# A change to a kernel

A Trainium2 kernel in raw Bass. Each change is traced through the code before it is run; then its result is given, and at the end why.

## The inputs

From the reference program:

~~~python
kernel_name = 'mk_gnn_resnorm_d4_gnn_r16_a645b5'
~~~

The reference program's inputs, by name, type and shape:

~~~text
x: float32 [3125, 64]
src: int32 [100000]
dst: int32 [100000]
edge_attr_4: float32 [100000, 4]
edge_type_9: int32 [100000]
node_vec: float32 [3125]
L0_gnn_Wq: float32 [64, 64]
L0_gnn_bq: float32 [64]
L0_gnn_Wk: float32 [64, 64]
L0_gnn_bk: float32 [64]
L0_gnn_Wv: float32 [64, 64]
L0_gnn_bv: float32 [64]
L0_gnn_Wo: float32 [64, 64]
L0_gnn_bo: float32 [64]
L0_gnn_Wf: float32 [64, 64]
L0_gnn_bf: float32 [64]
L0_gnn_gamma: float32 [64]
L0_gnn_beta: float32 [64]
L1_gnn_W: float32 [64, 64]
L1_gnn_We: float32 [3, 64]
L1_gnn_be: float32 [64]
L1_gnn_Wpre: float32 [192, 64]
L1_gnn_bpre: float32 [64]
L1_gnn_Wpost: float32 [832, 64]
L1_gnn_bpost: float32 [64]
L1_gnn_Wih: float32 [64, 192]
L1_gnn_bih: float32 [192]
L1_gnn_Whh: float32 [64, 192]
L1_gnn_bhh: float32 [192]
L2_gnn_W1a: float32 [64, 128]
L2_gnn_b1a: float32 [128]
L2_gnn_W1b: float32 [128, 128]
L2_gnn_b1b: float32 [128]
L2_gnn_W2a: float32 [128, 128]
L2_gnn_b2a: float32 [128]
L2_gnn_W2b: float32 [128, 128]
L2_gnn_b2b: float32 [128]
L2_gnn_Wlin: float32 [128, 64]
L2_gnn_blin: float32 [64]
L3_gnn_weights: float32 [3, 18, 64, 64]
L3_gnn_biases: float32 [3, 18, 64]
~~~

## The kernel

This version passes the check below. Parts that the changes do not touch are left out, as marked.

~~~python
from contextlib import ExitStack, nullcontext
import concourse.bass as bass
from concourse import mybir
F32 = mybir.dt.float32
# ... lines 5 to 10 stand in the diff
P = 128
N, E, C, R = 3125, 100000, 64, 9
NB = 25
NP = NB * P
NV = N // NB
HEADS, HD = 4, 16
SLOTS = 16
# ... lines 18 to 20 left out
ROW = 125
NROW = E // ROW
NSTAGE = 2
# ... lines 24 to 32 stand in the diff
    dram = lambda name, shape, dt=F32: nc.dram_tensor(name, shape, dt, kind="Internal").ap()
    rec_tab = dram("rec_tab", [E + SLOTS, REC], I32)
    tmin_tab = dram("tmin_tab", [NROW])
# ... lines 36 to 44 stand in the diff
    h1_tab = dram("h1_tab", [NP, 2 * C])
    cnt_tab = dram("cnt_tab", [NP, R])
    with ExitStack() as ctx:
        sb = lambda name, shape, dt=F32: ctx.enter_context(nc.sbuf_tensor(name, shape, dt))
        sem = lambda name: ctx.enter_context(nc.semaphore(name))
        arena = sb("arena", [P, 26600])
        def at(off, parts, *shape, dt=F32):
            n = 1
            for s in shape:
                n *= s
            v = arena[0:parts, off:off + n]
            if dt != F32:
                v = v.bitcast(dt)
            if len(shape) == 2:
                v = v.rearrange("p (a b) -> p a b", b=shape[1])
            if len(shape) == 3:
                v = v.rearrange("p (a b c) -> p a b c", b=shape[1], c=shape[2])
            return v
# ... lines 63 to 69 left out
        junk_dve = at(22575, P, NP)
        tminB = at(25775, P, NROW)
# ... lines 72 to 83 stand in the diff
        accS1 = at(17300, P, NB, C)
        accS2 = at(18900, P, NB, C)
        aR = at(20500, P, NB, C)
        mpR = at(22100, P, NB, C)
        sR = at(23700, P, NB, C)
# ... lines 89 to 112 stand in the diff
        ewm = sb("ewm", [P, SLOTS])
        eam = sb("eam", [P, 3, SLOTS])
        score = [sb(f"score{u}", [P, SLOTS, HEADS]) for u in range(2)]
        expd = [sb(f"expd{u}", [P, SLOTS, HEADS]) for u in range(2)]
        red = sb("red", [P, 2 * C + 4])
        eqt = sb("eqt", [P, R, SLOTS])
# ... lines 119 to 128 stand in the diff
        slotI = sb("slotI", [P, SLOTS], I32)
        slotF = sb("slotF", [P, SLOTS])
        relI = sb("relI", [P, R], I32)
        relF = sb("relF", [P, R])
        laneI = sb("laneI", [P, P], I16)
        codeI = sb("codeI", [P, NB * R], I16)
        gI = sb("gI", [P, SP_], I32)
        gF = sb("gF", [P, SP_])
# ... lines 137 to 141 left out
        info = sb("info", [P, NB, 3], I32)
        infoR = sb("infoR", [P, NB, 3], I32)
# ... lines 144 to 152 stand in the diff
        ones = sb("ones", [P, P])
        epsb = sb("epsb", [P, 1])
# ... lines 155 to 174 left out
        tp = ctx.enter_context(nc.psum_tensor("tp", [P, 2, 512], F32))
        mm = ctx.enter_context(nc.psum_tensor("mm", [P, 2, 512], F32))
        l3 = ctx.enter_context(nc.psum_tensor("l3", [P, 3, 512], F32))
        hist = ctx.enter_context(nc.psum_tensor("hist", [P, 512], F32))
# ... lines 179 to 190 left out
        steps_done, steps_out, steps_in = sem("steps_done"), sem("steps_out"), sem("steps_in")
        tp_full, tp_evac = sem("tp_full"), sem("tp_evac")
        mm_full, mm_evac = sem("mm_full"), sem("mm_evac")
        act_q, act_r = sem("act_q"), sem("act_r")
        stage_out = [sem(f"stage_out{k}") for k in range(NSTAGE)]
        stage_ready, own_x_out = sem("stage_ready"), sem("own_x_out")
        we_spread, row_cmp = sem("we_spread"), sem("row_cmp")
        own_in = sem("own_in")
        x1_done, x2_done, wv_done, ab_done, agg_done, out_done = (
            sem(n) for n in ("x1_done", "x2_done", "wv_done", "ab_done", "agg_done", "out_done"))
        b_out, x2_out, h1_done, h1_out = sem("b_out"), sem("x2_out"), sem("h1_done"), sem("h1_out")
        z_done = sem("z_done")
        edge_full = sem("edge_full")
        hist_in, hist_oh, hist_mm, hist_done, hist_out, hist_back = (
            sem(n) for n in ("hist_in", "hist_oh", "hist_mm", "hist_done", "hist_out", "hist_back"))
        cnt_in = sem("cnt_in")
# ... lines 207 to 212 stand in the diff
                self.win_ready = sem(name + "_win_ready")
                self.rec_landed = [sem(f"{name}_rec_landed{u}") for u in range(2)]
                self.rows_landed = [sem(f"{name}_rows_landed{u}") for u in range(2)]
                self.free = sem(name + "_free")
        LOOP0, LOOP1, LOOP2, LOOP3 = (Gather(f"loop{n}") for n in range(4))
# ... lines 218 to 220 left out
        RANK_DVE = 12
        TP_H1 = 8 * len(GROUPS)
# ... lines 223 to 228 stand in the diff
        def bc(ap2, n):
            return ap2.unsqueeze(2).to_broadcast([ap2.shape[0], ap2.shape[1], n])
        def bm(ap2, n):
            return ap2.unsqueeze(1).to_broadcast([ap2.shape[0], n, ap2.shape[1]])
        @block.sync
        def _(sp):
            dma = sp.dma_start
            row = lambda v: v.rearrange("(a n) -> a n", a=1)
            dma(dst_sb, a["dst"].rearrange("(p n) -> p n", p=EP)).then_inc(edges_in, 16)
            dma(src_sb, a["src"].rearrange("(p n) -> p n", p=EP)).then_inc(edges_in, 16)
            dma(typ_sb, a["edge_type_9"].rearrange("(p n) -> p n", p=EP)).then_inc(edges_in, 16)
# ... lines 240 to 243 left out
            sp.wait_ge(tmin_cast, 1)
            dma(tmin_tab.rearrange("(p n) -> p n", p=EP), tmin_small).then_inc(tmin_out, 16)
            sp.wait_ge(tmin_out, 16)
            dma(tminB, row(tmin_tab).to_broadcast([P, NROW])).then_inc(tmin_in, 16)
            sp.wait_ge(rec_built, 1)
            dma(rec_tab[0:E, :].rearrange("(p n) c -> p n c", p=EP), rec_sb).then_inc(rec_out, 16)
            dma(rec_tab[E:, :].rearrange("(a n) c -> a (n c)", a=1), zrow[:].bitcast(I32)).then_inc(rec_out, 16)
            kv_rows = kv_tab.rearrange("(p b) c -> p b c", b=NB)
            own_rows = own_tab.rearrange("(p b) c -> p b c", b=NB)
            dma(own_rows[:, :, 2 * C:], xN[:]).then_inc(own_x_out, 16)
# ... lines 254 to 260 stand in the diff
            dma(start_tab[NP:].rearrange("(a n) -> a n", a=1), totF[0:1, 1:2]).then_inc(start_out, 16)
            sp.wait_ge(start_out, 32)
            dma(S(END_), start_tab[1:].rearrange("(p b) -> p b", b=NB)).then_inc(end_in, 16)
            sp.wait_ge(key_done, 1)
# ... lines 265 to 283 stand in the diff
            pool.iota(slotI[:], pattern=[[1, SLOTS]], base=0, channel_multiplier=0).then_inc(consts, 1)
            pool.iota(relI[:], pattern=[[1, R]], base=0, channel_multiplier=0).then_inc(consts, 1)
            pool.iota(gI[:], pattern=[[1, SP_]], base=0, channel_multiplier=SP_).then_inc(consts, 1)
            pool.iota(laneI[:], pattern=[[1, P]], base=0, channel_multiplier=0,
                      allow_small_or_imprecise_dtypes=True).then_inc(consts, 1)
            pool.iota(codeI[:], pattern=[[1, NB * R]], base=0, channel_multiplier=0,
                      allow_small_or_imprecise_dtypes=True).then_inc(consts, 1)
# ... lines 291 to 297 left out
            pool.affine_select(out=ident[:], in_=ident[:], compare_op=ALU.not_equal, fill=1.0, base=0,
                               pattern=[[-1, P]], channel_multiplier=1).then_inc(consts, 1)
            pool.affine_select(out=triI[:], in_=triI[:], compare_op=ALU.is_gt, fill=1.0, base=0,
                               pattern=[[-1, NB]], channel_multiplier=1).then_inc(consts, 1)
            pool.affine_select(out=triE[:], in_=triE[:], compare_op=ALU.is_ge, fill=1.0, base=0,
                               pattern=[[-1, NB]], channel_multiplier=1).then_inc(consts, 1)
# ... lines 304 to 306 left out
            def scatter(table, index, src, **kw):
                return pool.indirect_dma_start(table, offs(ap=index, axis=0), src, None, **kw)
            pool.wait_ge(row_index, 1)
            dst_rows = a["dst"].rearrange("(t n) -> t n", n=ROW)
            for b in range(NB):
                gather(dstrow[:, b], dst_rows, SI(0)[:, b:b + 1]).then_inc(row_in, 16)
            pool.wait_ge(rank_done, 1)
            for b in range(NB):
                scatter(info_tab, SI(3)[:, b:b + 1], info[:, b]).then_inc(info_out, 16)
            pool.wait_ge(info_in, 16)
            for k in range(NSTAGE):
                pool.wait_ge(stage_out[k], 32 * len(PAIRS[k::NSTAGE]))
            pool.wait_ge(own_x_out, 16)
# ... lines 320 to 332 stand in the diff
                        for s in range(SLOTS // SUB):
                            if s == 2:
                                pool.wait_ge(L.win_ready, 2 * i + u + 2)
                                pool.wait_ge(L.free, 2 * i + u + 2)
                                pool.sem_inc(pool_steps, 1)
                                gather(rec[1 - u][:].rearrange("p s c -> p (s c)"), rec_tab,
                                       win[1 - u][:]).then_inc(L.rec_landed[1 - u], 16)
                            with (pool.If(left >= s * SUB + 1) if s else nullcontext()):
                                for j in range(s * SUB, s * SUB + SUB):
                                    gather(buf[u][:, j], table, rec[u][:, j, 0:1]).then_inc(
# ... lines 343 to 365 stand in the diff
                gather(cntR[:, b, 0], cnt_tab, infoR[:, b, 0:1]).then_inc(cnt_in, 16)
            pool.wait_ge(final_done, 1)
            for b in range(NB):
                scatter(out, infoR[:, b, 0:1], sumL3[:, b], bounds_check=N - 1, oob_is_err=False).then_inc(
# ... lines 370 to 372 left out
        def _(pe):
            ring = {"tp": 0, "mm": 0}
            def transpose_group(aps):
# ... lines 376 to 378 left out
                for j, ap in enumerate(aps):
                    last = pe.transpose(tp[0:ap.shape[1], k % 2, j * P:(j + 1) * P], ap, ident[:])
# ... lines 381 to 386 left out
            def product_group(parts):
# ... lines 388 to 390 left out
                for rows, cols, terms in parts:
                    for t, (l, r) in enumerate(terms):
                        last = pe.matmul(mm[0:rows, k % 2, cols[0]:cols[1]], l, r,
# ... lines 394 to 396 left out
            cols = lambda b: slice(b * P, (b + 1) * P)
# ... lines 398 to 410 left out
            pe.transpose(l3[0:NB, 0, 0:P], S(DEGR_), ident[:]).then_inc(degT_full, 1)
            pe.wait_ge(nit_done, 1)
            pe.matmul(l3[:, 1, 0:NB], bcast[:, 0], triI[:], start=True, stop=True)
# ... lines 414 to 429 stand in the diff
                product_group([(P, (C * j, C * (j + 1)), [(T1[0:C + 1, cols(b)], Wo[:])])
                               for j, b in enumerate(g)])
            pe.wait_ge(x1_done, 1)
            transpose_all(lambda b: x1R[:, b])
            for g in GROUPS:
                product_group([(C, (0, P * len(g)), [(W1[:], T2[0:C, g[0] * P:(g[-1] + 1) * P])])])
            pe.wait_ge(mm_evac, ring["mm"])
# ... lines 437 to 442 stand in the diff
                    transpose_group([agg[:, b, 2 * h:2 * h + 2].rearrange("p a c -> p (a c)") for b in g])
            pe.wait_ge(tp_evac, ring["tp"])
# ... lines 445 to 450 left out
            for pair in PAIRS:
                parts = []
# ... lines 453 to 459 left out
            def mlp(Wa, Wb, src, rows):
# ... lines 461 to 463 left out
                first = ring["mm"] - len(GROUPS)
                for n, g in enumerate(GROUPS):
# ... lines 466 to 474 stand in the diff
                product_group([(P, (C * j, C * (j + 1)), [(hT[:, cols(b)], Wlin[:])]) for j, b in enumerate(g)])
            pe.wait_ge(x3_done, 1)
            transpose_all(lambda b: x1R[:, b])
            for b in range(NB):
                if b:
                    pe.wait_ge(l3_used, b)
                for j in range(3):
                    last = pe.matmul(l3[:, j, 0:6 * C], T1[0:C + 1, cols(b)],
                                     Wrel[:, 6 * j:6 * j + 6].rearrange("k r n -> k (r n)"), start=True, stop=True)
                last.then_inc(l3_full, 1)
        @block.scalar
        def _(act):
            row = lambda v: v.rearrange("(a n) -> a n", a=1)
            ring = {"tp": 0, "mm": 0, "q": 0}
# ... lines 489 to 537 left out
            act.wait_ge(key_in, 16)
            for b in range(RANK_DVE, NB):
# ... lines 540 to 551 stand in the diff
                act.activation(S(STD_), S(VAR_), ACT.Sqrt, bias=epsb[:], scale=1.0 / C).then_inc(act_r, 1)
            std()
# ... lines 554 to 584 left out
        def _(dve):
            ring = {"mm": 0, "q": 0, "stage": 0}
            tt, ts, stt, red_ = dve.tensor_tensor, dve.tensor_scalar, dve.scalar_tensor_tensor, dve.tensor_reduce
            d = dve.drain
            def mm_take(fn):
                k = ring["mm"]
                dve.wait_ge(mm_full, k + 1)
                fn(mm[:, k % 2]).then_inc(mm_evac, 1)
                ring["mm"] = k + 1
            def ask(ins):
                ins.then_inc(act_q, 1)
                ring["q"] += 1
                dve.wait_ge(act_r, ring["q"])
            dve.memset(xN[96:P], 0.0)
            dve.memset(nv[96:P], 0.0)
            dve.memset(T1[C:C + 1], 1.0)
# ... lines 601 to 606 stand in the diff
            d().then_inc(pads_clear, 1)
            dve.wait_ge(consts, NCONST)
            dve.tensor_copy(nodeF[:], nodeI[:])
# ... lines 610 to 615 stand in the diff
            dve.tensor_copy(rec_sb[:, :, 5], typ_sb)
            dve.tensor_copy(rec_sb[:, :, 1:5], attr_sb.bitcast(I32)).then_inc(rec_built, 1)
# ... lines 618 to 641 left out
            dve.tensor_copy(edgeB[:].rearrange("p a c -> p (a c)"), mm[:, ring["mm"] % 2, 0:4 * C])
# ... lines 643 to 668 left out
            dve.wait_ge(rank_act, 1)
# ... lines 670 to 676 stand in the diff
            stt(out=SI(3), in0=SI(4), scalar=float(NB), in1=SI(2), op0=ALU.mult, op1=ALU.add).then_inc(rank_done, 1)
# ... lines 678 to 683 left out
            dve.tensor_copy(S(REM_), S(DEGR_)).then_inc(deg_done, 1)
# ... lines 685 to 691 stand in the diff
            dve.tensor_copy(S(NIT_)[0:NB, 0:1], SI(5)[0:NB, 1:2])
# ... lines 693 to 700 left out
            tt(ind3, bc(gF[:], NB), bm(cum[:, 0], SP_), ALU.is_ge)
            ts(totI[:, 1:2], cum[:, 0, NB - 1:NB], 1.0, None, op0=ALU.add)
# ... lines 703 to 708 stand in the diff
            ts(totI[:, 0:1], totI[:, 0:1], float(HI + 1), None, op0=ALU.max)
            d()
            red_(tabF[:, 1], indw[:, :, 0:NB - 1], X_AXIS, ALU.add)
            d()
# ... lines 713 to 721 stand in the diff
            d()
# ... lines 723 to 728 left out
            stt(out=code, in0=code, scalar=float(R), in1=htyp, op0=ALU.mult, op1=ALU.add)
# ... lines 730 to 736 stand in the diff
            def begin_loop(L):
# ... lines 738 to 744 stand in the diff
                p_ = small[:, PTR_, bass.ds(blk, 1)]
                ts(win[u][:], p_, float(E), None, op0=ALU.min)
                d()
# ... lines 748 to 755 stand in the diff
                ts(mask[:], slotF[:], r_, None, op0=ALU.is_lt)
# ... lines 757 to 759 left out
            def reset_loop():
# ... lines 761 to 775 stand in the diff
                tt(eqt[:], eqt[:], bm(mask[:], R), ALU.mult)
                d()
                red_(redt[:], eqt[:], X_AXIS, ALU.add)
                d()
                t_ = accT[:, bass.ds(blk, 1), :]
                tt(t_, t_, redt[:].unsqueeze(1), ALU.add)
                wait_rows(LOOP0, i, u)
                q_ = ownR[:, bass.ds(blk, 1), 0:C].to_broadcast([P, SLOTS, C])
                tt(prod[:, :, 0:C], G[u][:, :, 0:C], q_, ALU.mult)
                d()
# ... lines 786 to 806 stand in the diff
                d()
                v_ = accV[:, bass.ds(blk, 1), :]
# ... lines 809 to 824 stand in the diff
                red_(S(MU_), src, X_AXIS, ALU.add)
# ... lines 826 to 872 left out
            for pair in PAIRS:
# ... lines 874 to 879 left out
                dve.tensor_copy(mpR[:, s], v[:, :, 2 * C:3 * C]).then_inc(mm_evac, 1)
# ... lines 881 to 883 left out
            tmp = prod[:, :, 0:C]
# ... lines 885 to 892 stand in the diff
                    ts(neg[:], mask[:], 1.0, BIG, op0=ALU.subtract, op1=ALU.mult)
# ... lines 894 to 902 left out
                    tt(tmp3, bc(eam[:, 2], C), bm(edgeB[:, 3], SLOTS), ALU.mult)
# ... lines 904 to 909 stand in the diff
                    d()
# ... lines 911 to 929 left out
                    d()
# ... lines 931 to 936 stand in the diff
            d()
# ... lines 938 to 989 left out
            def sum_loop(L, buf, acc, w):
                for u in range(2):
                    dve.memset(buf[u], 0.0)
                dve.memset(acc, 0.0)
                begin_loop(L)
                pairs = dve.value_load(totI[0:1, 0:1], min_val=HI + 1, max_val=STEPS // 2 - 1)
                with dve.Fori(0, pairs) as i:
                    for u in range(2):
                        blk = step_head(L, i, u)
                        wait_rows(L, i, u)
                        tt(prod[:, :, 0:w], buf[u], bc(mask[:], w), ALU.mult)
                        d()
                        red_(red[:, 0:w], prod[:, :, 0:w].rearrange("p s c -> p c s"), X_AXIS, ALU.add)
                        d()
                        v_ = acc[:, bass.ds(blk, 1), :]
# ... lines 1005 to 1017 stand in the diff
            for g in GROUPS:
# ... lines 1019 to 1071 left out
~~~

## The check

Each version is built for the chip and then run in the instruction-level simulator with its race detector on. The run must end, and the outputs must be finite and agree with the reference within bounds. A version can fail by a data race, a semaphore race, a deadlock, NaN or inf, wrong values, a read of memory that it has not written, or a refusal by the build. The simulator fills memory that was never written with NaN and refuses most reads of bytes that still belong to an earlier tile. The race detector takes semaphore waits and drains, with what follows from them, as order. Queue order serves between TensorE's matmuls and transposes, except in the row-tile case below; on another engine it does not order a compute instruction's write after an earlier compute instruction's read, whatever the distance. It also counts as data races, when nothing orders them, two engines on one PSUM bank and 32-partition quadrant, reads included; two matmuls from different row tiles of one tiling mode into one bank and quadrant; and two Pool instructions in which different Q7 cores both read or both write the same 16 partitions, the cores being counted from each operand's start partition. A wait on an engine's compute instruction covers its earlier compute instructions. Most reads of SBUF or PSUM bytes last written under another tensor's name are refused, padding included.

## Change 1, to the kernel above

~~~diff
--- before.py
+++ after.py
@@ -5,6 +5,7 @@
 BF16 = mybir.dt.bfloat16
 I32 = mybir.dt.int32
 I16 = mybir.dt.int16
+U8 = mybir.dt.uint8
 ALU = mybir.AluOpType
 ACT = mybir.ActivationFunctionType
 X_AXIS = mybir.AxisListType.X
@@ -24,9 +25,12 @@
 STEPS = 6400
 SP_ = STEPS // P
 HT, HI = 16, 25
+GT = 9
+GW = GT * P
 KEY = 4096.0
 BIG = 1.0e30
 EPS = 1e-5
+KV = 2 * C + 2
 GROUPS = [list(range(g, min(g + 4, NB))) for g in range(0, NB, 4)]
 PAIRS = [list(range(g, min(g + 2, NB))) for g in range(0, NB, 2)]
 def build(nc, a, out):
@@ -36,9 +40,9 @@
     start_tab = dram("start_tab", [NP + 1])
     key_tab = dram("key_tab", [NP])
     info_tab = dram("info_tab", [NP, 3], I32)
-    blk_tab = dram("blk_tab", [STEPS], I16)
-    left_tab = dram("left_tab", [STEPS], I16)
-    kv_tab = dram("kv_tab", [NP, 2 * C])
+    step_tab = dram("step_tab", [STEPS], I16)
+    kv_tab = dram("kv_tab", [NP, KV])
+    at_tab = dram("at_tab", [NB, P, NP], BF16)
     own_tab = dram("own_tab", [NP, 3 * C])
     b_tab = dram("b_tab", [NP, C])
     x2_tab = dram("x2_tab", [NP, C])
@@ -72,12 +76,17 @@
         junk_act = at(12500, P, NP)
         ind3 = at(16250, P, SP_, NB)
         indw = at(17500, P, SP_, NB)
-        G = [at(0, P, SLOTS, 2 * C), at(2048, P, SLOTS, 2 * C)]
-        G1 = [at(0, P, SLOTS, C), at(2048, P, SLOTS, C)]
-        prod = at(4096, P, SLOTS, 2 * C)
-        weighted = at(6144, P, SLOTS, C + HEADS)
+        G = [at(0, P, SLOTS, KV), at(2080, P, SLOTS, KV)]
+        G1 = [at(0, P, SLOTS, C), at(2080, P, SLOTS, C)]
+        G3 = [at(0, P, SLOTS, 2 * C), at(2080, P, SLOTS, 2 * C)]
+        prod = at(4160, P, SLOTS, 2 * C)
+        weighted = at(6208, P, SLOTS, C + HEADS)
         ownR = at(7296, P, NB, 3 * C)
         accV = at(12100, P, NB, C + HEADS)
+        onehot = at(13800, P, 4 * GW, dt=BF16).rearrange("p (r s c) -> p r s c", r=2, s=4)
+        colI = at(18408, P, GW // 2, dt=I16)
+        atS = at(23450, P, NP // 2, dt=BF16)
+        packed = at(25050, P, GW, dt=I32)
         hsrc = at(19450, ROW, NROW, dt=I32)
         accMx = at(14100, P, NB, C)
         accMn = at(15700, P, NB, C)
@@ -89,24 +98,29 @@
         agg = at(7296, P, NB, 4, C)
         aggT = [at(14100, P, NP), at(17300, P, NP)]
         gates = at(0, P, NB, 4 * C)
-        h1R = at(7296, P, NB, 2 * C)
-        acc3 = at(10496, P, NB, 2 * C)
-        acc2 = at(14100, P, NB, C)
-        hT = at(15700, P, NP)
-        cntR = at(18900, P, NB, 2, R)
+        atL = [at(NP // 2 * k, P, NP // 2, dt=BF16) for k in range(5)]
+        h1R = at(8000, P, NB, 2 * C)
+        acc3 = at(11200, P, NB, 2 * C)
+        acc2 = at(11200, P, NB, C)
+        hT = at(14400, P, NP)
+        parts2 = at(17600, P, NB * 3 * C // 2, dt=BF16).rearrange("p (b k c) -> p b k c", b=NB, k=3)
+        parts3 = at(17600, P, NB * 3 * C, dt=BF16).rearrange("p (b k c) -> p b k c", b=NB, k=3)
+        cntR = at(22400, P, NB, 2, R)
         prodL3 = at(0, P, 2 * R * C)
         sumL3 = at(23700, P, NB, C)
         T1 = sb("T1", [P, NP])
         T2 = sb("T2", [P, NP])
         xN = sb("xN", [P, NB, C])
         x1R = sb("x1R", [P, NB, C])
-        stepB = sb("step_block", [1, STEPS], I16)
-        stepL = sb("step_left", [1, STEPS], I16)
+        stepW = sb("step_word", [1, STEPS], I16)
         stage = sb("stage", [P, NSTAGE, 2, 4 * C])
         accT = sb("accT", [P, NB, R])
         histo = sb("histo", [P, NB * R])
         rec = [sb(f"rec{u}", [P, SLOTS, REC], I32) for u in range(2)]
         win = [sb(f"win{u}", [P, 1], I32) for u in range(2)]
+        digit = sb("digit", [P, SLOTS])
+        codes = sb("codes", [P, NB, 2])
+        identB = sb("identB", [P, P], BF16)
         mask = sb("mask", [P, SLOTS])
         neg = sb("neg", [P, SLOTS])
         pos = sb("pos", [P, SLOTS])
@@ -119,10 +133,10 @@
         redt = sb("redt", [P, R])
         oh_lo = sb("oh_lo", [ROW, 2, 4, P], BF16)
         oh_hi = sb("oh_hi", [ROW, 2, 4, NB * R], BF16)
-        part = at(21050, ROW, NROW)
-        code = at(21850, ROW, NROW)
+        part = sb("hist_part", [ROW, NROW])[:]
+        code = sb("hist_code", [ROW, NROW])[:]
         htyp = at(22650, ROW, NROW, dt=I32)
-        zerosb = sb("zerosb", [P, NB * R], BF16)
+        zerosb = sb("zerosb", [P, GW // 3], BF16)
         ident = sb("ident", [P, P])
         nodeI = sb("nodeI", [P, NB], I32)
         nodeF = sb("nodeF", [P, NB])
@@ -144,9 +158,9 @@
         bcast = sb("bcast", [NB, 2, P])
         cum = sb("cum", [P, 3, NB])
         fval = sb("fval", [P, 2, NB])
-        tabF = sb("tabF", [P, 2, SP_])
-        tabI = sb("tabI", [P, 2, SP_], I16)
-        totI = sb("totI", [P, 2], I32)
+        tabF = sb("tabF", [P, 3, SP_])
+        tabI = sb("tabI", [P, SP_], I16)
+        totI = sb("totI", [P, 3], I32)
         totF = sb("totF", [P, 2])
         nv = sb("nv", [P, NB])
         lsum = sb("lsum", [P, 2])
@@ -207,6 +221,13 @@
         x3_done, l3_full, l3_used, final_done, final_out = (
             sem(n) for n in ("x3_done", "l3_full", "l3_used", "final_done", "final_out"))
         pool_steps = sem("pool_steps")
+        codes_done, codes_out = sem("codes_done"), sem("codes_out")
+        col_ready = sem("col_ready")
+        oh_ready, oh_summed = sem("oh_ready"), sem("oh_summed")
+        a_copied, a_bytes = sem("a_copied"), sem("a_bytes")
+        at_full, at_ready, at_out = sem("at_full"), sem("at_ready"), sem("at_out")
+        at_in = [sem(f"at_in{k}") for k in range(5)]
+        parts_ready, conv_full, conv_evac = sem("parts_ready"), sem("conv_full"), sem("conv_evac")
         score_ready, exp_ready = sem("score_ready"), sem("exp_ready")
         class Gather:
             def __init__(self, name):
@@ -223,6 +244,11 @@
         MM_MLP = [2 * len(GROUPS) + 1 + len(GROUPS) + 3 * len(PAIRS), 5 * len(GROUPS) + 1 + len(GROUPS) - len(GROUPS) + 3 * len(PAIRS)]
         tmin_small = at(26575, EP, 10)
         hsrc_q = at(20250, ROW, NROW, dt=I32)
+        WMAX = 64 * (NB - 1) + 32 + SLOTS
+        block_of = lambda word: nc.s_assert_within(word >> 6, 0, NB - 1)
+        at_banks = [tp[:, 0], tp[:, 1], mm[:, 0], mm[:, 1]]
+        conv_banks = [l3[:, 0], l3[:, 1], l3[:, 2], hist[:], mm[:, 1]]
+        a_blk = T2[:, 0:3 * GW // 2].bitcast(BF16).rearrange("p (k c) -> p k c", k=3)
         K_, CNT_, START_, END_, DEG_, KEYN_, NKEY_, RANK_, RA_, RB_, DEGR_, PTR_, REM_, MAXD_, NIT_, ZP_, SAFE_, HAS_, RATIO_, MU_, VAR_, STD_, LOGD_, CNTT_ = range(24)
         S = lambda k: small[:, k, :]
         SI = lambda k: smallI[:, k, :]
@@ -254,7 +280,7 @@
             for k, pair in enumerate(PAIRS):
                 s, b = k % NSTAGE, slice(pair[0], pair[-1] + 1)
                 sp.wait_ge(stage_ready, k + 1)
-                dma(kv_rows[:, b], stage[:, s, 0:len(pair), 0:2 * C]).then_inc(stage_out[s], 16)
+                dma(kv_rows[:, b, 0:2 * C], stage[:, s, 0:len(pair), 0:2 * C]).then_inc(stage_out[s], 16)
                 dma(own_rows[:, b, 0:2 * C], stage[:, s, 0:len(pair), 2 * C:]).then_inc(stage_out[s], 16)
             sp.wait_ge(start_done, 1)
             dma(start_tab[0:NP].rearrange("(p b) -> p b", b=NB), S(START_)).then_inc(start_out, 16)
@@ -265,19 +291,30 @@
             dma(key_tab.rearrange("(p b) -> p b", b=NB), S(KEYN_)).then_inc(key_out, 16)
             sp.wait_ge(key_out, 16)
             dma(keyB, row(key_tab).to_broadcast([P, NP])).then_inc(key_in, 16)
+            sp.wait_ge(codes_done, 1)
+            dma(kv_rows[:, :, 2 * C:], codes[:]).then_inc(codes_out, 16)
             sp.wait_ge(info_out, 16 * NB)
             dma(infoR[:], info_tab.rearrange("(p b) c -> p b c", b=NB)).then_inc(info_in, 16)
             sp.wait_ge(steps_done, 1)
-            dma(blk_tab.rearrange("(p n) -> p n", p=P), tabI[:, 0]).then_inc(steps_out, 16)
-            dma(left_tab.rearrange("(p n) -> p n", p=P), tabI[:, 1]).then_inc(steps_out, 16)
-            sp.wait_ge(steps_out, 32)
-            dma(stepB[:], row(blk_tab)).then_inc(steps_in, 16)
-            dma(stepL[:], row(left_tab)).then_inc(steps_in, 16)
+            dma(step_tab.rearrange("(p n) -> p n", p=P), tabI[:]).then_inc(steps_out, 16)
+            sp.wait_ge(steps_out, 16)
+            dma(stepW[:], row(step_tab)).then_inc(steps_in, 16)
             dma(hsrc, a["src"].rearrange("(p n) -> p n", p=ROW)).then_inc(hist_in, 16)
             dma(htyp, a["edge_type_9"].rearrange("(p n) -> p n", p=ROW)).then_inc(hist_in, 16)
+            for b in range(NB):
+                sp.wait_ge(at_ready, b + 1)
+                dma(at_tab[b], atS).then_inc(at_out, 16)
             sp.wait_ge(hist_done, 1)
             dma(cnt_tab.rearrange("(p b) c -> p b c", b=NB),
                 histo[:].rearrange("p (b c) -> p b c", c=R)).then_inc(hist_out, 16)
+            sp.wait_ge(at_out, 16 * NB)
+            sp.wait_ge(x2_done, 1)
+            big = sp.value_load(totI[0:1, 2:3], min_val=0, max_val=1)
+            with sp.If(big < 1):
+                for s in range(2 * NB):
+                    if s >= 5:
+                        sp.wait_ge(conv_full, s - 4)
+                    dma(atL[s % 5], at_tab[s % NB]).then_inc(at_in[s % 5], 16)
         @block.gpsimd
         def _(pool):
             pool.iota(nodeI[:], pattern=[[1, NB]], base=0, channel_multiplier=NB).then_inc(consts, 1)
@@ -320,13 +357,14 @@
             pool.wait_ge(rec_out, 32)
             for b in range(NB):
                 gather(ownR[:, b], own_tab, infoR[:, b, 0:1]).then_inc(own_in, 16)
-            def gather_loop(L, buf, table, base):
+            def gather_loop(L, buf, table):
                 pairs = pool.value_load(totI[0:1, 0:1], min_val=HI + 1, max_val=STEPS // 2 - 1)
                 pool.wait_ge(L.win_ready, 1)
                 gather(rec[0][:].rearrange("p s c -> p (s c)"), rec_tab, win[0][:]).then_inc(L.rec_landed[0], 16)
                 with pool.Fori(0, pairs) as i:
                     for u in range(2):
-                        left = pool.value_load(stepL[0:1, bass.ds(2 * i + u, 1)], min_val=0, max_val=SLOTS)
+                        word = pool.value_load(stepW[0:1, bass.ds(2 * i + u, 1)], min_val=0, max_val=WMAX)
+                        left = word & 31
                         pool.wait_ge(L.rec_landed[u], 16 * (i + 1))
                         pool.wait_ge(L.free, 2 * i + u + 1)
                         pool.sem_inc(pool_steps, 1)
@@ -343,23 +381,28 @@
                                         L.rows_landed[u], 16)
                 pool.wait_ge(L.rec_landed[0], 16 * (pairs + 1))
                 pool.sem_inc(pool_steps, 1)
-            pool.wait_ge(steps_in, 32)
-            gather_loop(LOOP0, G, kv_tab, 0)
+            pool.wait_ge(steps_in, 16)
+            pool.iota(colI, pattern=[[1, GW]], base=0, channel_multiplier=0,
+                      allow_small_or_imprecise_dtypes=True).then_inc(col_ready, 1)
+            pool.wait_ge(codes_out, 16)
+            gather_loop(LOOP0, G, kv_tab)
             pool.wait_ge(ab_done, 1)
             for b in range(NB):
                 scatter(b_tab, infoR[:, b, 0:1], sR[:, b]).then_inc(b_out, 16)
             pool.wait_ge(b_out, 16 * NB)
-            gather_loop(LOOP1, G1, b_tab, 0)
+            gather_loop(LOOP1, G1, b_tab)
             pool.wait_ge(x2_done, 1)
-            for b in range(NB):
-                scatter(x2_tab, infoR[:, b, 0:1], xN[:, b]).then_inc(x2_out, 16)
-            pool.wait_ge(x2_out, 16 * NB)
-            gather_loop(LOOP2, G1, x2_tab, 0)
-            pool.wait_ge(tp_evac, TP_H1)
-            for b in range(NB):
-                scatter(h1_tab, infoR[:, b, 0:1], h1R[:, b]).then_inc(h1_out, 16)
-            pool.wait_ge(h1_out, 16 * NB)
-            gather_loop(LOOP3, G, h1_tab, 0)
+            big = pool.value_load(totI[0:1, 2:3], min_val=0, max_val=1)
+            with pool.If(big > 0):
+                for b in range(NB):
+                    scatter(x2_tab, infoR[:, b, 0:1], xN[:, b]).then_inc(x2_out, 16)
+                pool.wait_ge(x2_out, 16 * NB)
+                gather_loop(LOOP2, G1, x2_tab)
+                pool.wait_ge(tp_evac, TP_H1)
+                for b in range(NB):
+                    scatter(h1_tab, infoR[:, b, 0:1], h1R[:, b]).then_inc(h1_out, 16)
+                pool.wait_ge(h1_out, 16 * NB)
+                gather_loop(LOOP3, G3, h1_tab)
             pool.wait_ge(hist_out, 16)
             pool.wait_ge(z_done, 2)
             for b in range(NB):
@@ -414,16 +457,42 @@
             pe.matmul(l3[:, 1, NB:2 * NB], bcast[:, 0], triE[:], start=True, stop=True)
             pe.matmul(l3[:, 1, 2 * NB:3 * NB], bcast[:, 1], ident[0:NB, 0:NB], start=True, stop=True).then_inc(
                 cum_full, 1)
-            pe.wait_ge(hist_oh, 1)
-            pe.matmul(hist[:, 0:NB * R], zerosb[:, 0:P], zerosb[:], start=True, stop=True)
-            with pe.Fori(0, HI) as i:
+            def clear_counts():
+                for j in range(3):
+                    pe.matmul(l3[:, j, 0:GW // 3], zerosb[:, 0:P], zerosb[:], start=True, stop=True)
+            def transpose_counts(done):
+                pe.wait_ge(at_ready, done - 1)
+                pe.wait_ge(a_bytes, done)
+                for t in range(NB):
+                    bank = at_banks[t // 8].bitcast(BF16)
+                    k, c = divmod(t, GT)
+                    last = pe.transpose(bank[:, (t % 8) * P:(t % 8 + 1) * P], a_blk[:, k, c * P:(c + 1) * P], identB[:])
+                last.then_inc(at_full, 1)
+            pe.wait_ge(tp_evac, ring["tp"])
+            pe.wait_ge(mm_evac, ring["mm"])
+            pe.wait_ge(steps_in, 16)
+            pe.wait_ge(oh_ready, 1)
+            clear_counts()
+            pairs = pe.value_load(totI[0:1, 0:1], min_val=HI + 1, max_val=STEPS // 2 - 1)
+            with pe.Fori(0, pairs) as i:
                 for u in range(2):
+                    word = pe.value_load(stepW[0:1, bass.ds(2 * i + u, 1)], min_val=0, max_val=WMAX)
+                    new, blk = word & 32, block_of(word)
+                    with pe.If(new > 0):
+                        pe.wait_ge(a_copied, blk)
+                        clear_counts()
                     for q in range(4):
-                        pe.wait_ge(hist_oh, 8 * i + 4 * u + q + 2)
+                        pe.wait_ge(oh_ready, 8 * i + 4 * u + q + 2)
                         for j in range(4):
-                            last = pe.matmul(hist[:, 0:NB * R], oh_lo[:, q % 2, j], oh_hi[:, q % 2, j],
-                                             start=False, stop=True, skip_group_check=True)
-                        last.then_inc(hist_mm, 1)
+                            for b3 in range(3):
+                                last = pe.matmul(l3[:, b3, 0:GW // 3], identB[:],
+                                                 onehot[:, q % 2, j, b3 * (GW // 3):(b3 + 1) * (GW // 3)],
+                                                 start=False, stop=True, skip_group_check=True)
+                        last.then_inc(oh_summed, 1)
+                    with pe.If(new > 0):
+                        transpose_counts(blk)
+            transpose_counts(NB)
+            pe.wait_ge(at_ready, NB)
             pe.wait_ge(wv_done, 1)
             transpose_all(lambda b: sR[:, b])
             for g in GROUPS:
@@ -437,6 +506,16 @@
             for pair in PAIRS:
                 product_group([(P, (4 * C * j, 4 * C * j + 3 * C), [(T1[0:C + 1, cols(b)], Wabm[:])])
                                for j, b in enumerate(pair)])
+            pe.wait_ge(hist_oh, 1)
+            pe.matmul(hist[:, 0:NB * R], zerosb[:, 0:P], zerosb[:, 0:NB * R], start=True, stop=True)
+            with pe.Fori(0, HI) as i:
+                for u in range(2):
+                    for q in range(4):
+                        pe.wait_ge(hist_oh, 8 * i + 4 * u + q + 2)
+                        for j in range(4):
+                            last = pe.matmul(hist[:, 0:NB * R], oh_lo[:, q % 2, j], oh_hi[:, q % 2, j],
+                                             start=False, stop=True, skip_group_check=True)
+                        last.then_inc(hist_mm, 1)
             pe.wait_ge(agg_done, 1)
             for h in range(2):
                 for g in GROUPS:
@@ -466,9 +545,28 @@
                     pe.wait_ge(mm_evac, first + n + 1)
                     product_group([(P, (0, P * len(g)), [(Wb[:], T2[:, g[0] * P:(g[-1] + 1) * P])])])
                 pe.wait_ge(mm_evac, ring["mm"])
+            def conv(c, parts):
+                pe.wait_ge(mm_evac, ring["mm"])
+                pe.wait_ge(parts_ready, c + 1)
+                w = parts.shape[2] * parts.shape[3]
+                with pe.Fori(0, 5) as i:
+                    for k in range(5):
+                        pe.wait_ge(at_in[k], 16 * (i + 5 * c + 1))
+                        pe.wait_ge(conv_evac, 5 * i + (k + 25 * c + 1))
+                        for t in range(NB):
+                            last = pe.matmul(conv_banks[k][:, 0:w], atL[k][:, cols(t)],
+                                             parts[:, t].rearrange("p k c -> p (k c)"),
+                                             start=(t == 0), stop=(t == NB - 1))
+                        last.then_inc(conv_full, 1)
+            pe.wait_ge(x2_done, 1)
+            big = pe.value_load(totI[0:1, 2:3], min_val=0, max_val=1)
+            with pe.If(big < 1):
+                conv(0, parts2)
             pe.wait_ge(z_done, 1)
             mlp(W1a, W1b, lambda b: sR[:, b], C)
             transpose_all(lambda b: hT[:, cols(b)])
+            with pe.If(big < 1):
+                conv(1, parts3)
             pe.wait_ge(z_done, 2)
             mlp(W2a, W2b, lambda b: h1R[:, b], P)
             for g in GROUPS:
@@ -540,12 +638,35 @@
                 act.activation(junk_act, keyB, ACT.Sign, bias=S(NKEY_)[:, b:b + 1], accum_out=S(RANK_)[:, b:b + 1])
                 last = act.drain()
             last.then_inc(rank_act, 1)
-            act.wait_ge(steps_in, 32)
+            def copy_counts(done):
+                act.activation(packed.rearrange("p (a c) -> p a c", a=3), l3[:, :, 0:GW // 3], ACT.Copy)
+                act.drain().then_inc(a_copied, 1)
+                act.wait_ge(at_full, done - 1)
+                act.activation(a_blk, packed.bitcast(U8).rearrange("p (c k) -> p k c", k=4)[:, 0:3],
+                               ACT.Copy).then_inc(a_bytes, 1)
+            def copy_tiles(done):
+                act.wait_ge(at_out, 16 * (done - 1))
+                act.wait_ge(at_full, done)
+                for j, bank in enumerate(at_banks):
+                    n = min(8 * P, NP - 8 * P * j)
+                    last = act.activation(atS[:, 8 * P * j:8 * P * j + n], bank[:, 0:n // 2].bitcast(BF16), ACT.Copy)
+                last.then_inc(at_ready, 1)
+            act.wait_ge(steps_in, 16)
             pairs = act.value_load(totI[0:1, 0:1], min_val=HI + 1, max_val=STEPS // 2 - 1)
             with act.Fori(0, pairs) as i:
                 for u in range(2):
+                    word = act.value_load(stepW[0:1, bass.ds(2 * i + u, 1)], min_val=0, max_val=WMAX)
+                    new, blk = word & 32, block_of(word)
+                    with act.If(new > 0):
+                        act.wait_ge(oh_summed, 8 * i + 4 * u + 2)
+                        copy_counts(blk)
                     act.wait_ge(score_ready, 2 * i + u + 1)
                     act.activation(expd[u][:], score[u][:], ACT.Exp, scale=1.0 / 8.0).then_inc(exp_ready, 1)
+                    with act.If(new > 0):
+                        copy_tiles(blk)
+            act.wait_ge(oh_summed, 8 * pairs + 2)
+            copy_counts(NB)
+            copy_tiles(NB)
             copy_all(T1, C)
             def std(first=True):
                 asked()
@@ -601,6 +722,7 @@
             dve.memset(T2[C:C + 1], 1.0)
             dve.memset(Wabm[C:C + 1, 0:2 * C], 0.0)
             dve.memset(zerosb[:], 0.0)
+            dve.memset(codes[:], 1.0)
             dve.memset(totF[:, 1:2], float(E))
             dve.memset(epsb[:], EPS)
             dve.memset(accT[:], 0.0)
@@ -610,6 +732,7 @@
             dve.tensor_copy(slotF[:], slotI[:])
             dve.tensor_copy(relF[:], relI[:])
             dve.tensor_copy(gF[:], gI[:])
+            dve.tensor_copy(identB[:], ident[:])
             dve.wait_ge(edges_in, 64)
             dve.tensor_copy(tmin_small, dst_sb[:, 0:EW:ROW]).then_inc(tmin_cast, 1)
             dve.tensor_copy(rec_sb[:, :, 0], src_sb)
@@ -670,7 +793,15 @@
             ts(S(RANK_)[:, RANK_DVE:], S(RANK_)[:, RANK_DVE:], float(NP - 1), 0.5, op0=ALU.add, op1=ALU.mult)
             d()
             dve.tensor_copy(SI(1), S(RANK_))
-            d()
+            ts(S(RA_), S(RANK_), float(GW), None, op0=ALU.is_ge)
+            ts(S(RB_), S(RANK_), float(2 * GW), None, op0=ALU.is_ge)
+            d()
+            ts(S(ZP_), S(RB_), 65280.0, 1.0, op0=ALU.mult, op1=ALU.add)
+            tt(S(RB_), S(RA_), S(RB_), ALU.add)
+            d()
+            stt(out=codes[:, :, 0], in0=S(RB_), scalar=-float(GW), in1=S(RANK_), op0=ALU.mult, op1=ALU.add)
+            stt(out=codes[:, :, 1], in0=S(RA_), scalar=255.0, in1=S(ZP_), op0=ALU.mult, op1=ALU.add)
+            d().then_inc(codes_done, 1)
             ts(SI(2), SI(1), 7, None, op0=ALU.logical_shift_right)
             ts(SI(4), SI(1), 127, None, op0=ALU.bitwise_and)
             d()
@@ -685,7 +816,7 @@
             dve.wait_ge(degT_full, 1)
             red_(S(MAXD_)[0:NB, 0:1], l3[0:NB, 0, 0:P], X_AXIS, ALU.max)
             d()
-            ts(SI(5)[0:NB, 0:1], S(MAXD_)[0:NB, 0:1], float(SLOTS - 1), None, op0=ALU.add)
+            ts(SI(5)[0:NB, 0:1], S(MAXD_)[0:NB, 0:1], 1.0, float(SLOTS - 1), op0=ALU.max, op1=ALU.add)
             d()
             ts(SI(5)[0:NB, 1:2], SI(5)[0:NB, 0:1], 4, None, op0=ALU.logical_shift_right)
             d()
@@ -703,6 +834,13 @@
             d()
             tt(fval[:, 1, 0:NB - 1], fval[:, 0, 1:NB], fval[:, 0, 0:NB - 1], ALU.subtract)
             red_(tabF[:, 0], ind3, X_AXIS, ALU.add)
+            d()
+            tt(ind3, bc(gF[:], NB), bm(cum[:, 0], SP_), ALU.is_equal)
+            ts(totI[:, 2:3], cum[:, 2, 0:1], 255.0, None, op0=ALU.is_gt)
+            d()
+            red_(tabF[:, 2], ind3[:, :, 0:NB - 1], X_AXIS, ALU.add)
+            d()
+            tt(ind3, bc(gF[:], NB), bm(cum[:, 0], SP_), ALU.is_ge)
             ts(totI[:, 0:1], totI[:, 1:2], 1, None, op0=ALU.logical_shift_right)
             d()
             tt(indw[:, :, 0:NB - 1], ind3[:, :, 0:NB - 1], bm(fval[:, 1, 0:NB - 1], SP_), ALU.mult)
@@ -713,9 +851,12 @@
             ts(tabF[:, 1], tabF[:, 1], fval[:, 0, 0:1], None, op0=ALU.add)
             d()
             stt(out=tabF[:, 1], in0=gF[:], scalar=-float(SLOTS), in1=tabF[:, 1], op0=ALU.mult, op1=ALU.add)
-            ts(tabI[:, 0], tabF[:, 0], float(NB - 1), None, op0=ALU.min)
-            d()
-            ts(tabI[:, 1], tabF[:, 1], 0.0, float(SLOTS), op0=ALU.max, op1=ALU.min)
+            ts(tabF[:, 0], tabF[:, 0], float(NB - 1), 64.0, op0=ALU.min, op1=ALU.mult)
+            d()
+            ts(tabF[:, 1], tabF[:, 1], 0.0, float(SLOTS), op0=ALU.max, op1=ALU.min)
+            stt(out=tabF[:, 0], in0=tabF[:, 2], scalar=32.0, in1=tabF[:, 0], op0=ALU.mult, op1=ALU.add)
+            d()
+            tt(tabI[:], tabF[:, 0], tabF[:, 1], ALU.add)
             d().then_inc(steps_done, 1)
             dve.wait_ge(hist_in, 32)
             ts(hsrc_q, hsrc, 5243.0, None, op0=ALU.mult)
@@ -730,7 +871,7 @@
             d().then_inc(hist_oh, 1)
             landed = [dve.alloc_register(f"rows_expected{u}") for u in range(2)]
             def wait_rows(L, i, u):
-                left = dve.value_load(stepL[0:1, bass.ds(2 * i + u, 1)], min_val=0, max_val=SLOTS)
+                left = dve.value_load(stepW[0:1, bass.ds(2 * i + u, 1)], min_val=0, max_val=WMAX) & 31
                 fours = dve.snap(((left + 3) >> 2) + (left < 1))
                 dve.reg_add(landed[u], landed[u], dve.snap(fours * 64))
                 dve.wait_ge(L.rows_landed[u], dve.snap(landed[u]))
@@ -738,7 +879,7 @@
                 for u in range(2):
                     dve.reg_mov(landed[u], 0)
                 for u in range(2):
-                    blk = dve.value_load(stepB[0:1, u:u + 1], min_val=0, max_val=NB - 1)
+                    blk = block_of(dve.value_load(stepW[0:1, u:u + 1], min_val=0, max_val=WMAX))
                     next_window(L, u, blk)
                 d().then_inc(L.free, 2)
             def next_window(L, u, blk):
@@ -748,8 +889,8 @@
                 ts(p_, p_, float(SLOTS), None, op0=ALU.add)
                 d().then_inc(L.win_ready, 1)
             def step_head(L, i, u):
-                blk = dve.value_load(stepB[0:1, bass.ds(2 * i + u, 1)], min_val=0, max_val=NB - 1)
-                ahead = dve.value_load(stepB[0:1, bass.ds(2 * i + u + 2, 1)], min_val=0, max_val=NB - 1)
+                blk = block_of(dve.value_load(stepW[0:1, bass.ds(2 * i + u, 1)], min_val=0, max_val=WMAX))
+                ahead = block_of(dve.value_load(stepW[0:1, bass.ds(2 * i + u + 2, 1)], min_val=0, max_val=WMAX))
                 dve.wait_ge(L.rec_landed[u], 16 * (i + 1))
                 next_window(L, u, ahead)
                 r_ = small[:, REM_, bass.ds(blk, 1)]
@@ -761,15 +902,18 @@
                 dve.tensor_copy(S(PTR_), infoR[:, :, 1])
                 dve.tensor_copy(S(REM_), S(DEGR_))
             flat = lambda ap: ap.rearrange("p s c -> p (s c)")
-            dve.wait_ge(steps_in, 32)
+            dve.wait_ge(steps_in, 16)
             dve.wait_ge(own_in, 16 * NB)
             dve.memset(accV, 0.0)
             dve.wait_ge(rec_out, 32)
             for u in range(2):
                 dve.memset(G[u], 0.0)
             begin_loop(LOOP0)
-            dve.wait_ge(steps_in, 32)
-            def step0(i, u, with_hist):
+            dve.wait_ge(steps_in, 16)
+            dve.wait_ge(col_ready, 1)
+            d().then_inc(oh_summed, 2)
+            d().then_inc(oh_ready, 1)
+            def step0(i, u):
                 blk = step_head(LOOP0, i, u)
                 tt(eqt[:], bm(rec[u][:, :, 5], R), bc(relF[:], SLOTS), ALU.is_equal)
                 d()
@@ -786,21 +930,21 @@
                 red_(score[u][:], prod[:, :, 0:C].rearrange("p s (h c) -> p s h c", h=HEADS), X_AXIS, ALU.add)
                 d()
                 ts(score[u][:], score[u][:], -40.0, 40.0, op0=ALU.max, op1=ALU.min).then_inc(score_ready, 1)
-                if with_hist:
-                    for q in range(4):
-                        g4 = 8 * i + 4 * u + q
-                        dve.wait_ge(hist_mm, g4 + 1)
-                        for j in range(4):
-                            t = bass.ds(16 * (2 * i + u) + 4 * q + j, 1)
-                            ts(oh_lo[:, q % 2, j], laneI[0:ROW], part[:, t], None, op0=ALU.is_equal)
-                            last = ts(oh_hi[:, q % 2, j], codeI[0:ROW], code[:, t], None, op0=ALU.is_equal)
-                        last.then_inc(hist_oh, 1)
+                tt(digit[:], G[u][:, :, 2 * C + 1], mask[:], ALU.mult)
+                d()
+                for q in range(4):
+                    dve.wait_ge(oh_summed, 8 * i + 4 * u + q + 1)
+                    for j in range(4):
+                        s = 4 * q + j
+                        last = ts(onehot[:, q % 2, j], colI, G[u][:, s, 2 * C:2 * C + 1], digit[:, s:s + 1],
+                                  op0=ALU.is_equal, op1=ALU.mult)
+                    last.then_inc(oh_ready, 1)
                 dve.wait_ge(exp_ready, 2 * i + u + 1)
                 e_ = weighted[:, :, C:C + HEADS]
                 tt(e_, expd[u][:], bc(mask[:], HEADS), ALU.mult)
                 d()
                 tt(weighted[:, :, 0:C].rearrange("p s (h c) -> p s h c", h=HEADS),
-                   G[u][:, :, C:].rearrange("p s (h c) -> p s h c", h=HEADS),
+                   G[u][:, :, C:2 * C].rearrange("p s (h c) -> p s h c", h=HEADS),
                    e_.unsqueeze(3).to_broadcast([P, SLOTS, HEADS, HD]), ALU.mult)
                 d()
                 red_(red[:, 0:C + HEADS], weighted.rearrange("p s c -> p c s"), X_AXIS, ALU.add)
@@ -809,16 +953,13 @@
                 tt(v_, v_, red[:, 0:C + HEADS].unsqueeze(1), ALU.add)
                 d().then_inc(LOOP0.free, 1)
             pairs = dve.value_load(totI[0:1, 0:1], min_val=HI + 1, max_val=STEPS // 2 - 1)
-            d().then_inc(hist_mm, 2)
-            with dve.Fori(0, HI) as i:
+            with dve.Fori(0, pairs) as i:
                 for u in range(2):
-                    step0(i, u, True)
-            with dve.Fori(HI, pairs) as i:
-                for u in range(2):
-                    step0(i, u, False)
+                    step0(i, u)
             dve.wait_ge(LOOP0.rec_landed[0], 16 * (pairs + 1))
-            dve.wait_ge(hist_mm, 8 * HI + 2)
-            dve.tensor_copy(histo[:], hist[:, 0:NB * R]).then_inc(hist_done, 1)
+            dve.wait_ge(at_full, NB)
+            dve.wait_ge(at_out, 16 * NB)
+            dve.memset(T2[C:C + 1], 1.0)
             flat3 = lambda ap: ap.rearrange("p b c -> p (b c)")
             scr = prod.rearrange("p s c -> p (s c)")[:, 0:NB * C].rearrange("p (b c) -> p b c", c=C)
             def layernorm(dst, src, dfin=True):
@@ -885,8 +1026,7 @@
             tmp2 = prod[:, :, C:]
             tmp3 = weighted[:, :, 0:C]
             pairs = dve.value_load(totI[0:1, 0:1], min_val=HI + 1, max_val=STEPS // 2 - 1)
-            with dve.Fori(0, pairs) as i:
-                for u in range(2):
+            def step1(i, u, with_hist):
                     blk = step_head(LOOP1, i, u)
                     ea = rec[u][:].bitcast(F32)
                     tt(ewm[:], ea[:, :, 4], mask[:], ALU.mult)
@@ -904,6 +1044,15 @@
                     d()
                     tt(tmp2, tmp2, tmp3, ALU.add)
                     wait_rows(LOOP1, i, u)
+                    if with_hist:
+                        for q in range(4):
+                            g4 = 8 * i + 4 * u + q
+                            dve.wait_ge(hist_mm, g4 + 1)
+                            for j in range(4):
+                                t = bass.ds(16 * (2 * i + u) + 4 * q + j, 1)
+                                ts(oh_lo[:, q % 2, j], laneI[0:ROW], part[:, t], None, op0=ALU.is_equal)
+                                last = ts(oh_hi[:, q % 2, j], codeI[0:ROW], code[:, t], None, op0=ALU.is_equal)
+                            last.then_inc(hist_oh, 1)
                     tt(tmp, G1[u], aR[:, bass.ds(blk, 1), :].to_broadcast([P, SLOTS, C]), ALU.add)
                     d()
                     tt(tmp, tmp, bc(ewm[:], C), ALU.mult)
@@ -931,6 +1080,15 @@
                     v_ = accMn[:, bass.ds(blk, 1), :]
                     tt(v_, v_, red[:, C:2 * C].unsqueeze(1), ALU.min)
                     d().then_inc(LOOP1.free, 1)
+            d().then_inc(hist_mm, 2)
+            with dve.Fori(0, HI) as i:
+                for u in range(2):
+                    step1(i, u, True)
+            with dve.Fori(HI, pairs) as i:
+                for u in range(2):
+                    step1(i, u, False)
+            dve.wait_ge(hist_mm, 8 * HI + 2)
+            dve.tensor_copy(histo[:], hist[:, 0:NB * R]).then_inc(hist_done, 1)
             dve.wait_ge(LOOP1.rec_landed[0], 16 * (pairs + 1))
             ts(S(HAS_), S(DEGR_), 0.0, None, op0=ALU.is_gt)
             ts(S(LOGD_), S(DEGR_), 1.0, None, op0=ALU.max)
@@ -1005,13 +1163,39 @@
                         tt(v_, v_, red[:, 0:w].unsqueeze(1), ALU.add)
                         d().then_inc(L.free, 1)
                 dve.wait_ge(L.rec_landed[0], 16 * (pairs + 1))
-            sum_loop(LOOP2, G1, acc2, C)
-            reset_loop()
+                reset_loop()
+            def conv_sums(c, src, parts, acc, w):
+                dve.tensor_copy(parts[:, :, 0], src)
+                d()
+                tt(acc, src, parts[:, :, 0], ALU.subtract)
+                d()
+                dve.tensor_copy(parts[:, :, 1], acc)
+                d()
+                tt(acc, acc, parts[:, :, 1], ALU.subtract)
+                d()
+                dve.tensor_copy(parts[:, :, 2], acc)
+                d().then_inc(parts_ready, 1)
+                if c == 0:
+                    d().then_inc(conv_evac, 5)
+                with dve.Fori(0, 5) as i:
+                    for k in range(5):
+                        dve.wait_ge(conv_full, 5 * i + (k + 25 * c + 1))
+                        red_(acc[:, bass.ds(5 * i + k, 1), :].rearrange("p a c -> p (a c)"),
+                             conv_banks[k][:, 0:3 * w].rearrange("p (k c) -> p c k", k=3), X_AXIS,
+                             ALU.add).then_inc(conv_evac, 1)
+            big = dve.value_load(totI[0:1, 2:3], min_val=0, max_val=1)
+            with dve.If(big < 1):
+                conv_sums(0, xN[:], parts2, acc2, C)
+            with dve.If(big > 0):
+                sum_loop(LOOP2, G1, acc2, C)
             tt(sR, xN[:], acc2, ALU.add)
             d().then_inc(z_done, 1)
             ring["mm"] += 2 * len(GROUPS)
             dve.wait_ge(tp_evac, TP_H1)
-            sum_loop(LOOP3, G, acc3, 2 * C)
+            with dve.If(big < 1):
+                conv_sums(1, h1R, parts3, acc3, 2 * C)
+            with dve.If(big > 0):
+                sum_loop(LOOP3, G3, acc3, 2 * C)
             tt(h1R, h1R, acc3, ALU.add)
             d().then_inc(z_done, 1)
             ring["mm"] += 2 * len(GROUPS)
~~~

### Trace

1. Hunks in order.
- Constants: `U8`, `GT`, `GW` = 1152, `KV` = 130.
- DRAM: `step_tab`, a wider `kv_tab`, and `at_tab`.
- Arena views: `G`, `G1`, `G3`, `prod`, `weighted`, `onehot`, `colI`, `atS`, `packed`, `atL`, `h1R`, `acc2/3`, `hT`, `parts2/3`, `cntR`.
- SBUF: `stepW`, `digit`, `codes`, `identB`, `hist_part`, `hist_code`, `zerosb`, `tabF`, `tabI`, `totI`.
- Semaphores: the `codes_*`, `oh_*`, `a_*`, `at_*`, `conv_*`, `col_ready` and `parts_ready` groups.
- Bank lists `at_banks` and `conv_banks`; `a_blk` in `T2`.
- SP: codes store, one step table, tile stores and loads.
- Pool: packed step words, `colI`, loops 2 and 3 under `big > 0`.
- PE: count sums into `l3`, transposes, the histogram moved to loop 1, `conv`.
- ACT: `copy_counts`, `copy_tiles`.
- DVE: rank codes, step words, `step0`, `step1`, `conv_sums`.

2. Arena. `G` rows take 16*130 = 2080 words, so the pair ends at 4160. `prod` ends at 6208, `weighted` at 7296, `ownR` at 12096 and `accV` at 13800. `onehot` ends at 13800+4608 = 18408 and `colI` at 18984. `atS` ends at 25050 and `packed` at 26202. Later, `atL` ends at 8000, `h1R` at 11200, `acc3` at 14400, `hT` at 17600, `parts3` at 22400 and `cntR` at 22850, with `sR` from 23700. These are disjoint. `colI` overlaps `indw` (17500 to 18750), but the iota follows `pool.wait_ge(steps_in, 16)`, which follows `steps_done`. Closed.

3. Step words. `word` = 64*block + 32*new + left, at most 1536+32+16 = 1584, which fits I16. `op0=ALU.max` with 1.0 gives every block at least one step, so the inclusive sums in `cum` are distinct and `new` is set once for each of blocks 1 to 24. In the table code each reuse of `ind3` has a `d()`: `red_(tabF[:, 2], ind3...)`, `d()`, `tt(ind3, ...)`. Closed.

4. Rank codes on DVE, line by line:
`ts(S(RA_), S(RANK_), float(GW), ...)`, `ts(S(RB_), S(RANK_), float(2 * GW), ...)`, `d()`.
`ts(S(ZP_), S(RB_), 65280.0, 1.0, ...)` reads RB_.
`tt(S(RB_), S(RA_), S(RB_), ALU.add)` writes RB_.
`d()` comes only after both. The values are right: rank 2400 gives RA 1, RB 1, ZP 65281, digit 65536 and index 2400-2304 = 96; rank 1200 gives digit 256 and index 48.
Is the write of RB_ ordered after the read by the preceding `ts`? Both instructions are on DVE, with no wait and no drain between them. The stated check says queue order on an engine other than TensorE does not order a write after an earlier read, whatever the distance. The `tt` reading RB_ itself is harmless, but the `ts` read is a separate instruction. The drain above them orders the earlier RB_ write only, and the drain below comes too late. The pair is therefore an unordered write after read over 25 columns of `small`. It is straight-line code, executed once on every schedule.

5. Count sums. DVE does `oh_summed` += 2, then `oh_ready` += 1. PE waits `oh_ready` >= 1 before its first increment. Step n (= 2i+u), q waits `oh_ready` >= 4n+q+2 on PE and `oh_summed` >= 4n+q+1 on DVE, so half q%2 is rewritten only after the sums of two quarters earlier. At n=0, q=2, DVE needs 3, which is 2 plus PE's first. ACT's wait for 4n+2 at a new block means all 4n earlier sums are done, and PE clears `l3` only after `a_copied` >= blk. The first clear uses `start=True`, which leaves the bits set over 384 columns, and the later matmuls add. Largest sum: 255*(1+256+65536) = 16777215, exact in fp32. Closed.

6. Tile copies. Each bf16 transpose bank takes 8*128*2 = 2048 bytes, one bank; the unit-step even runs are legal. PE waits on the last `tp_evac` and `mm_evac` first and ends with `pe.wait_ge(at_ready, NB)`. ACT waits `at_out` >= 16*(done-1) before rewriting `atS`. For block 1, PE waits `at_ready` 0 and `a_bytes` 1; ACT reaches `a_bytes` without needing that transpose, so no cycle arises. Closed.

7. Histogram in loop 1. `part` and `code` now have their own storage, so `aR` and `mpR` do not overwrite them. `hist_mm` starts at 2, and PE's first increment needs `hist_oh` >= 2, which DVE gives after that. The last wait, 8*25+2 = 202, matches 200 sums. Closed.

8. `conv`. For load s, SP waits `conv_full` >= s-4, so s=5 waits for conv 0. Slot k waits 16*(i+5c+1): 16 first, 48 at i=2, 160 last. PE conv s waits `conv_evac` >= s+1; with 5 seeded, conv 24 needs 25, meaning evacuations 0 to 19. DVE then runs reductions 20 to 24 with only `.then_inc(conv_evac, 1)`.
What orders those writes before `tt(sR, xN[:], acc2, ALU.add)`? The `conv_full` 25 wait covers reductions only up to 19. No `d()` follows the loop in `conv_sums`, and the skipped `If(big > 0)` body holds the only drains. The Trainium skill's Vector engine page says the pipeline's own DRAIN does not make a same-engine read after write safe without a semaphore or an intervening op. The last reduction writes `acc2[:, 24]` and the next DVE datapath instruction reads it. This is a second unordered pair, and it repeats for `acc3` into `h1R`.

9. Space and legality. Replacing two step tables by one frees 12800 bytes, while `hist_part` and `hist_code` take 6400 and the other additions are small, so SBUF does not grow. The conv reads take 192 or 384 fp32 columns from one bank, and the operands are bf16 against bf16. ACT, not Pool, reads PSUM for the counts. No refusal shows in the printed lines.

10. Weighing. The RB_ pair in step 4 is met first and is certain. The missing order after `conv_sums` in step 8 comes later and is also independent of timing when `big` is 0. Semaphore counts, banks and values otherwise close. The forecast is a data race, first on `S(RB_)` between the `ZP_` computation and the in-place add.

Verdict before the run: it fails with a data race (chance of passing: 10 in 100).

### Result

The version failed with a data race.

~~~text
RaceCondition: Single-core race (core 0)
READ(arena) without proper synchronization with prior op WRITE(arena) which is DVE instruction #5570, but this READ is only synchronized with DVE instructions through #5569.
Prior Instruction I-5738 : DVE TensorReduce out=[dt.float32@arena_set:R[DVE_tmp_5745][[26600, 128], [1, 64]]] in=[dt.float32@l3_set:[[1536, 128], [1, 64], [64, 3]]] op=AluOpType.add axis=AxisListType.X  update:S[conv_evac]++1
Current Instruction I-6081 : DVE TensorTensor out=[dt.float32@arena_set+23700:[[26600, 128], [1, 1600]]] in=[dt.float32@xN_set:[[1600, 128], [1, 1600]], dt.float32@arena_set+11200:[[26600, 128], [1, 1600]]] op=AluOpType.add 
~~~

## Trying a fix

Step 8 found it: the unordered write is the last `conv_sums` reduction, I-5738, DVE #5570; I-6081 reads `acc2` at 11200 and is synchronized only through #5569. A `d()` after the loop covers both calls. Step 4's `RB_` pair, not named by the message, also gets one.

~~~diff
--- before.py
+++ after.py
@@ -798,4 +798,5 @@
             d()
             ts(S(ZP_), S(RB_), 65280.0, 1.0, op0=ALU.mult, op1=ALU.add)
+            d()
             tt(S(RB_), S(RA_), S(RB_), ALU.add)
             d()
@@ -1184,4 +1185,5 @@
                              conv_banks[k][:, 0:3 * w].rearrange("p (k c) -> p c k", k=3), X_AXIS,
                              ALU.add).then_inc(conv_evac, 1)
+                d()
             big = dve.value_load(totI[0:1, 2:3], min_val=0, max_val=1)
             with dve.If(big < 1):
~~~

The drain at the end of `conv_sums` orders all 25 reductions before `acc2` is added into `sR`, and `acc3` into `h1R`. The other drain separates the read of `RB_` from its rewrite. Neither changes a semaphore count, a value or a space total. The risk is a fault in what runs after the reported read: the second `conv`, the final stage or a left-out line, none of which the failed run reached with certainty. Chance of passing: 85 in 100.

The patched version ran through, but was refused by a rule of the check.

~~~text
negative_wait: it waits on a semaphore against a negative constant, or a register that may be negative, for which a chip waits for ever: leave such a wait out: ['Activation_tmp_3452', 'Activation_tmp_3466', 'Activation_tmp_3505', 'Activation_tmp_3519', 'PE_tmp_1969', 'PE_tmp_2092']
loaded_wait: it waits on a semaphore against a value that is loaded from memory and that nothing bounds; a chip waits for ever on a negative one: load it with value_load(min_val=, max_val=), which asserts them, or wait against max(value, 0): ['Activation_tmp_3452', 'Activation_tmp_3466', 'Activation_tmp_3505', 'Activation_tmp_3519', 'PE_tmp_1969', 'PE_tmp_2092']
~~~

### A second try, on top of the first

The first cause was right: both races are gone, and the run ended. A refusal they hid now shows. `block_of` bounds a block by 0 to `NB - 1`, so `done - 1` may be -1. That matches six waits: on ACT, `at_full` in `copy_counts` and `at_out` in `copy_tiles`, each built for two values of `u`; on PE, `at_ready` in `transpose_counts`, twice. The guard `new > 0` excludes block 0 at run time, but the bound does not show it. The repair needs the same order without a subtraction. `copy_tiles` of the previous block already waited for `at_full` at `done - 1`, so that wait can go. The other two can stand at the end of the previous call, as `at_out` at `16 * done` and `at_ready` at `done`; steps visit blocks 1 to 24 in order.

~~~diff
--- before.py
+++ after.py
@@ -462,5 +462,4 @@
                     pe.matmul(l3[:, j, 0:GW // 3], zerosb[:, 0:P], zerosb[:], start=True, stop=True)
             def transpose_counts(done):
-                pe.wait_ge(at_ready, done - 1)
                 pe.wait_ge(a_bytes, done)
                 for t in range(NB):
@@ -469,4 +468,5 @@
                     last = pe.transpose(bank[:, (t % 8) * P:(t % 8 + 1) * P], a_blk[:, k, c * P:(c + 1) * P], identB[:])
                 last.then_inc(at_full, 1)
+                pe.wait_ge(at_ready, done)
             pe.wait_ge(tp_evac, ring["tp"])
             pe.wait_ge(mm_evac, ring["mm"])
@@ -642,9 +642,7 @@
                 act.activation(packed.rearrange("p (a c) -> p a c", a=3), l3[:, :, 0:GW // 3], ACT.Copy)
                 act.drain().then_inc(a_copied, 1)
-                act.wait_ge(at_full, done - 1)
                 act.activation(a_blk, packed.bitcast(U8).rearrange("p (c k) -> p k c", k=4)[:, 0:3],
                                ACT.Copy).then_inc(a_bytes, 1)
             def copy_tiles(done):
-                act.wait_ge(at_out, 16 * (done - 1))
                 act.wait_ge(at_full, done)
                 for j, bank in enumerate(at_banks):
@@ -652,4 +650,5 @@
                     last = act.activation(atS[:, 8 * P * j:8 * P * j + n], bank[:, 0:n // 2].bitcast(BF16), ACT.Copy)
                 last.then_inc(at_ready, 1)
+                act.wait_ge(at_out, 16 * done)
             act.wait_ge(steps_in, 16)
             pairs = act.value_load(totI[0:1, 0:1], min_val=HI + 1, max_val=STEPS // 2 - 1)
~~~

No wait subtracts from a loaded block now. The new risk is a cycle. PE waits for ACT's tile copy, which needs `score_ready` of the same step and `at_full`, both given before; ACT waits for SP's store, which needs only `at_ready` and the earlier stores. Neither closes a loop. `atS`, `a_blk` and the transpose banks keep their order, and the previous run had already ended, so only the moved waits are untested. Chance of passing: 91 in 100.

The patched version passed the check.

The run confirms the build and check pass (not run on a chip). The drain cures the race. "last `conv_sums` reduction" is wrong: the message's reads `l3_set` from its start, slot `k` = 0. "both races are gone" overstates: `RB_` was never reported, and its drain was never tested alone. "the same order" is false: the moved waits order more, giving up overlap of PE and ACT with the tile copy and store.

## Why change 1 failed

The deciding rule is in the check's text: semaphore waits and drains count as order, and DVE's queue order does not. Before the change `sum_loop` ran unconditionally and ended every step with `d().then_inc(L.free, 1)`.

The Vector engine page agrees that a same-engine read after write needs a semaphore, yet finds one intervening DVE op enough. Reduction 20 has four behind it. Reduction 24 has none, but its elements are read last in the 1600. Harm on a chip is therefore unclear.

The refusal's rule stands in its own text: a wait's value must be bounded so that it cannot be negative, since a chip waits for ever on a negative one. `new > 0` keeps block 0 out, so such a wait was not to be expected here. What was missing is a bound that shows it. Before the change, no printed line waited on a loaded block number.

The trace in hindsight. The forecast of a data race was right, but the trace ranked a wrong cause first; step 8, its second fault, is the real one. Its count "covers reductions only up to 19" recounts exactly.

Step 4's "The pair is therefore an unordered write after read" is not borne out: those `RB_` lines run earlier, and the failing run got past them without a report. The printed text does not settle why the checker accepts them. Step 10's "The RB_ pair in step 4 is met first and is certain" is false: the first pair reported is the reduction into `arena` against the add.

Step 9's "No refusal shows in the printed lines" is false too. The waits on `done - 1` stand there, with a block bounded from 0. The race hid that refusal until the first try. The first try's drain after the loop removes the race. The second try satisfies the refusal's rule, but it removes no wait that would have been negative at run time, since `new > 0` already kept block 0 out.

To carry over. When a ring loop's results are read whole after the loop, count which iterations the last handshake covers. Those within the ring's depth need a drain or wait before a same-engine read. A wait on a value computed from a loaded one also needs a bound that shows it cannot be negative, even where a guard already keeps it from being so.
